# A change to a kernel

A Trainium2 kernel in raw Bass. Each change is traced through the code before it is run; then its result is given, and at the end why.

## The inputs

From the reference program:

~~~python
kernel_name = 'mk_decoder_postln_d1_seqx_r8_51ae5a'
~~~

The reference program's inputs, by name, type and shape:

~~~text
x: float32 [16, 128, 256]
ctx_512: float32 [16, 128, 64]
L0_attn_W_to_kv: float32 [64, 256]
L0_attn_W_compress: float32 [32, 64]
L0_attn_ln_gamma: float32 [32]
L0_attn_ln_beta: float32 [32]
L0_attn_W_q_comp: float32 [32, 32]
L0_attn_W_kv_comp: float32 [64, 32]
L0_attn_W_comp2lat: float32 [64, 32]
L0_attn_W_out_res: float32 [256, 64]
L0_attn_b_out_res: float32 [256]
L0_xattn_Wq: float32 [256, 256]
L0_xattn_Wkv_expand: float32 [512, 64]
L0_xattn_Wout: float32 [256, 256]
L0_ffn_rw1: float32 [256, 128]
L0_ffn_rw2: float32 [128, 8]
L0_ffn_w1: float32 [8, 256, 1024]
L0_ffn_b1: float32 [8, 1024]
L0_ffn_w2: float32 [8, 1024, 256]
L0_ffn_b2: float32 [8, 256]
~~~

## The kernel

This version passes the check below. Parts that the changes do not touch are left out, as marked.

~~~python
from contextlib import ExitStack
import numpy as np
import concourse.bass as bass
from concourse import mybir
from concourse.alu_op_type import AluOpType as ALU
ACT = mybir.ActivationFunctionType
AX = mybir.AxisListType
F32 = mybir.dt.float32
BF16 = mybir.dt.bfloat16
F16 = mybir.dt.float16
I32 = mybir.dt.int32
P = 128
B = 16
D = 256
DC = D // P
LAT = 64
CMP = 32
NS = P // CMP
NG = B // NS
H = 16
HD = D // H
HC = H // NS
E = 8
I = 1024
IC = I // P
TOP = 2
EPS = 1e-5
NEG = -1e30
SW = 2 * P
ST = SW // P
SLOT_BLOCKS = B * P * TOP // SW + E
SLOTS = SLOT_BLOCKS * SW
WARM = (0, 0, 0, 0, 0, 8, 8, 0)
def rope_tables():
    inv = (np.float32(1.0) / np.float32(10000.0) ** (np.arange(0, CMP, 2, dtype=np.float32) / np.float32(CMP))).astype(np.float32)
    fr = np.arange(P, dtype=np.float32)[:, None] * inv[None, :]
    cos = np.concatenate([np.cos(fr), np.cos(fr)], 1).T
    sin = np.concatenate([-np.sin(fr), np.sin(fr)], 1).T
    return np.tile(cos, (NS, 1)).astype(np.float32), np.tile(sin, (NS, 1)).astype(np.float32)
def build(nc, a, out, debug=False):
    with ExitStack() as ctx:
        def sb(name, shape, dt=F32):
            return ctx.enter_context(nc.sbuf_tensor(name, shape, dt))
        def sem(name):
            return ctx.enter_context(nc.semaphore(name))
        bank = [ctx.enter_context(nc.psum_tensor(f"bank{i}", [P, 512], F32)) for i in range(8)]
# ... lines 47 to 50 left out
        X = sb("X", [P, B, D])
        XT = sb("XT", [P, DC, B * P])
        spare = [w1x[:, (E - 2) * 2 * DC * I:].bitcast(F32), w2x[:, (E - 2) * 2 * IC * D:].bitcast(F32)]
        taken = [0, 0]
        def early(side, shape):
            rows, n = shape[0], int(np.prod(shape[1:]))
            v = spare[side][0:rows, taken[side]:taken[side] + n]
            taken[side] += n
            return v.rearrange("p (a b) -> p a b", a=shape[1]) if len(shape) == 3 else v
# ... lines 60 to 74 left out
        ident = sb("ident", [P, P])
# ... lines 76 to 87 left out
        wk = sb("work", [P, 11 * 512])
        def work(n, w=512):
            return wk[:, n * 512:n * 512 + w]
# ... lines 91 to 104 left out
        rmax = [sb(f"rmax{i}", [P, NS]) for i in range(2)]
        rsum = sb("rsum", [P, NS])
        rinv = sb("rinv", [P, H])
        res = sb("res", [P, D])
        SB = SLOT_BLOCKS
        xhl = wk[:, 0:B * D].bitcast(BF16).rearrange("p (b h d) -> p b h d", b=B, h=2)
        hr = [wk[:, B * D:B * D + 512], wk[:, B * D + 512:B * D + 1024]]
        rw1 = sb("rw1", [P, DC, P])
        rw2 = sb("rw2", [P, E])
        b1s = sb("b1s", [P, E * IC])
        zrow = zrow32.bitcast(BF16)
        identh = sb("identh", [P, P], F16)
        trib = sb("trib", [P, P], BF16)
# ... lines 118 to 134 left out
        RING = 4
# ... lines 136 to 141 left out
        CA = XT[:, 0, 0:4 * P].rearrange("p (b k) -> p b k", b=B)
# ... lines 143 to 150 left out
        mv = sb("mv", [P, B, 2])
        rst = sb("rst", [P, B])
# ... lines 153 to 156 left out
        const = sem("const")
# ... lines 158 to 168 left out
        xs = nc.dram_tensor("x_by_slot", (SLOTS, 2 * D), BF16).ap()
        ys = nc.dram_tensor("y_by_slot", (SLOTS, D), F32).ap()
        loads_prep = [(wtokv, a["w_to_kv"]), (wcmpT, a["w_compressT"]), (wresT, a["w_resT"]), (wc2l4, a["w_c2l4"]),
                      (gamma4, a["gamma4"]), (beta4, a["beta4"]), (wbd, a["wbd"]), (cosT, a["cos"]), (sinT, a["sin"])]
        loads_att = [(wq_raw, a["wqx"].rearrange("(c p) n -> p c n", p=P)), (wk_raw, a["wkx"]), (wv_raw, a["wvx"]),
                     (wox, a["wox"].rearrange("(c p) n -> p c n", p=P))]
        HB = B // 2
        (r_x2T, r_x2Tev, r_hT, r_gelu, r_lg, r_r, r_exp, r_tot, r_cr, r_meta, r_hi, r_split, r_zero, r_scat,
         r_ca, r_caT, r_caTev, r_ld, r_b2) = [sem("r_" + n) for n in (
            "x2T", "x2Tev", "hT", "gelu", "lg", "r", "exp", "tot", "cr", "meta", "hi", "split", "zero", "scat",
            "ca", "caT", "caTev", "ld", "b2")]
        (f_turn, f_tev, f_g1, f_gelu, f_hi, f_lo, f_g2, f_yev, f_z) = [sem("f_" + n) for n in (
            "turn", "tev", "g1", "gelu", "hi", "lo", "g2", "yev", "z")]
        f_ld = [sem("f_ld0"), sem("f_ld1")]
        f_st = [sem("f_st0"), sem("f_st1")]
        n_g = [sem(f"n_gather{i}") for i in range(RING)]
# ... lines 185 to 190 left out
        def item(half, p, u):
            if p == 0:
                base = half * (2 * DC * I) + u * I
                return stage[u], w1x[:, bass.ds(base, I)], w1x[:, bass.ds(base + DC * I, I)].bitcast(F16)
            w = w2x[:, bass.ds(half * (IC * 2 * D) + u * IC * D, IC * D)].rearrange("p (c h n) -> p c h n", c=IC // 2, h=2)
            return stage[u].rearrange("p (c n) -> p c n", c=IC // 2), w[:, :, 0, :], w[:, :, 1, :].bitcast(F16)
        @block.sync
        def _(sp):
            for t, src in loads_prep[:8]:
                sp.dma_start(t[:], src).then_inc(ld_prep, 16)
            for c in range(DC):
                sp.dma_start(XT[:, c, :], a["xT"][c * P:(c + 1) * P, :]).then_inc(ld_xT, 16)
            sp.dma_start(sinT[:], a["sin"]).then_inc(ld_prep, 16)
            sp.dma_start(X[:], a["x"].rearrange("(b p) d -> p b d", p=P)).then_inc(ld_x, 16)
# ... lines 205 to 207 left out
            for t, src in ((rw1, a["rw1"].rearrange("(c p) n -> p c n", p=P)), (rw2, a["rw2"]), (b1s, a["b1"]),
                           (zsel, a["zsel"])):
                sp.dma_start(t[:], src).then_inc(r_ld, 16)
            sp.wait_ge(r_zero, 1)
            sp.dma_start(xs.rearrange("(n p) w -> p n w", p=P), zrow.unsqueeze(1).broadcast_to([P, SB * ST, 2 * D])).then_inc(r_zero, 16)
            def load_context(b):
                sp.dma_start(ctxb[:], a["ctxT"][:, bass.ts(b, P)]).then_inc(ld_ctx, 16)
            def load(b, half, p, old):
                if old != "last":
# ... lines 217 to 236 left out
            def fload(n, half, p, old):
                if old:
                    sp.wait_ge(f_turn, n - 1)
                sp.dma_start(e_xb[p].rearrange("p (r w) -> p r w", r=ST),
                             xs[bass.ts(n, SW), :].rearrange("(r p) w -> p r w", p=P)).then_inc(f_ld[p], 16)
            def fstore(n, half, p):
                sp.wait_ge(f_yev, n + 1)
                sp.dma_start(ys[bass.ts(n, SW), :].rearrange("(r p) d -> p r d", p=P),
                             e_y[p].rearrange("p (r d) -> p r d", r=ST)).then_inc(f_st[p], 16)
# ... lines 246 to 299 left out
            def finish(b):
                pool.wait_ge(x_ve, b + 1)
                pool.tensor_tensor(out=rst[:, 0:1], in0=ve[:, 0:1], in1=neg_half[:, 0:1], op=ALU.pow).then_inc(x_rs, 1)
            def context(b):
                pool.wait_ge(x_chi, b + 1)
                pool.tensor_tensor(out=ctx_lo[:], in0=ctxb[:], in1=ctx_hi[:], op=ALU.subtract).then_inc(x_clo, 1)
            def rest(b, half, p, u):
                raw, hi, lo = item(half, p, u)
                pool.wait_ge(x_hi, 2 * b + u + 1)
                pool.tensor_tensor(out=lo, in0=raw, in1=hi, op=ALU.subtract).then_inc(x_conv, 1)
            def batch(b, p, half, where):
                if where != B - 1:
                    context(b + 1)
                rest(b, half, p, 0)
                if where not in (0, 1):
                    finish(b - 2)
                rest(b, half, p, 1)
# ... lines 317 to 339 left out
            def gather(b):
                if b >= RING:
                    pool.wait_ge(n_c2, b - RING + 1)
                for k in range(TOP):
                    pool.indirect_dma_start(yb[k][b % RING], None, ys,
                                            bass.IndirectOffsetOnAxis(ap=slotI[:, k * B + b:k * B + b + 1], axis=0)).then_inc(n_g[b % RING], 16)
# ... lines 346 to 354 left out
        def _(pe):
# ... lines 356 to 383 left out
            def scores(j):
                if j >= 2:
                    pe.wait_ge(a_sub, j - 1)
                bk = bank[j % 2]
                mm(bk[:].rearrange("p (g s) -> p g s", g=NG), identb[:], maskb[:].unsqueeze(1).broadcast_to([P, NG, P]),
                   start=True, stop=False, skip_group_check=True)
                sl = slice(CMP * j, CMP * (j + 1))
                for g in range(NG):
                    last = mm(bk[:, g * P:(g + 1) * P], qr_t[sl, g * P:(g + 1) * P], kr_t[sl, g * P:(g + 1) * P],
                              start=False, stop=(g == NG - 1), skip_group_check=True)
                last.then_inc(a_s, 1)
            def turn(j):
                pe.wait_ge(a_pn, j + 1)
                if j >= 2:
                    pe.wait_ge(a_tev, j - 1)
                for g in range(NG):
                    last = nc.tensor.transpose(bank[2 + j % 2][:, g * P:(g + 1) * P], pr[j % 2][:, g * P:(g + 1) * P], ident[:])
                last.then_inc(a_t, 1)
            def mix(j):
                pe.wait_ge(a_tev, j + 1)
                for g in range(NG):
                    b = NS * g + j
                    last = mm(bank[4][CMP * j:CMP * (j + 1), g * P:(g + 1) * P], vsb[:, b * CMP:(b + 1) * CMP],
                              pT[j % 2][:, g * P:(g + 1) * P], start=True, stop=True)
                last.then_inc(a_o, 1)
# ... lines 409 to 448 left out
            def q_proj(b, part, first):
                if first:
                    pe.wait_ge(l_tev, NS * 2)
                    pe.wait_ge(x_ws, 6)
                elif part == 0:
                    pe.wait_ge(x_klo, b)
                for n in range(part * HC // 2, (part + 1) * HC // 2):
                    dst = bank[4][:, n * P:(n + 1) * P]
                    for c in range(DC):
                        hi = x1T_hi[:, c, bass.ds(b, 1), :].rearrange("p a t -> p (a t)")
                        lo = x1T_lo[:, c, bass.ds(b, 1), :].rearrange("p a t -> p (a t)")
                        w_hi, w_lo = wq_hi[:, c, n * P:(n + 1) * P], wq_lo[:, c, n * P:(n + 1) * P]
                        mm(dst, w_hi, hi, start=(c == 0), stop=False)
                        mm(dst, w_hi, lo, start=False, stop=False)
                        last = mm(dst, w_lo, hi, start=False, stop=(c == DC - 1))
                if part == 1:
                    last.then_inc(x_q, 1)
            def k_proj(b):
                pe.wait_ge(x_clo, b + 1)
                pe.wait_ge(x_qlo, b + 1)
                c_hi, c_lo = ctx_hi[:], ctx_lo[:]
                for n in range(HC):
                    dst = bank[4][:, n * P:(n + 1) * P]
                    w_hi, w_lo = wk_hi[:, n * P:(n + 1) * P], wk_lo[:, n * P:(n + 1) * P]
                    mm(dst, w_hi, c_hi, start=True, stop=False)
                    mm(dst, w_hi, c_lo, start=False, stop=False)
                    last = mm(dst, w_lo, c_hi, start=False, stop=True)
                last.then_inc(x_k, 1)
            def v_proj(b, first):
                if not first:
                    pe.wait_ge(x_vev, b)
                c_hi, c_lo = ctx_hi[:], ctx_lo[:]
                dst = bank[5][:, 0:D]
                mm(dst, c_hi, wv_hi[:], start=True, stop=False)
                mm(dst, c_hi, wv_lo[:], start=False, stop=False)
                mm(dst, c_lo, wv_hi[:], start=False, stop=True).then_inc(x_v, 1)
            def s2(b, j, p, early):
                n = 4 * b + j
                if j == 0:
                    pe.wait_ge(x_klo, b + 1)
                if not early:
                    pe.wait_ge(x_sub, n - 1)
                bk = bank[j % 2]
                mm(bk[:].rearrange("p (g s) -> p g s", g=HC), identb[:], maskb[:].unsqueeze(1).broadcast_to([P, HC, P]),
                   start=True, stop=False, skip_group_check=True)
                sl = slice(CMP * j, CMP * (j + 1))
                for c in range(HC):
                    dst, cs = bk[:, c * P:(c + 1) * P], slice(c * P, (c + 1) * P)
                    mm(dst, q_hi[p][sl, cs], k_hi[p][sl, cs], start=False, stop=False, skip_group_check=True)
                    mm(dst, q_hi[p][sl, cs], k_lo[p][sl, cs], start=False, stop=False, skip_group_check=True)
                    last = mm(dst, q_lo[p][sl, cs], k_hi[p][sl, cs], start=False, stop=(c == HC - 1), skip_group_check=True)
                last.then_inc(x_s, 1)
            def t2(b, j, early):
                n = 4 * b + j
                pe.wait_ge(x_exp, n + 1)
                if not early:
                    pe.wait_ge(x_tev, n - 1)
                for c in range(HC):
                    last = nc.tensor.transpose(bank[2 + j % 2][:, c * P:(c + 1) * P], pr[j % 2][:, c * P:(c + 1) * P], ident[:])
                last.then_inc(x_t, 1)
            def pv2(b, j, p, first):
                n = 4 * b + j
                pe.wait_ge(x_tev, n + 1)
                if j == 0:
                    pe.wait_ge(x_vev, b + 1)
                    if not first:
                        pe.wait_ge(x_on, b)
                for c in range(HC):
                    h = NS * c + j
                    dst = bank[7][:, h * (HD + 1):(h + 1) * (HD + 1)]
                    hi, lo = pT_hi[j % 2][:, c * P:(c + 1) * P], pT_lo[j % 2][:, c * P:(c + 1) * P]
                    mm(dst, hi, v_hi[p][:, h, :], start=True, stop=False)
                    mm(dst, hi, v_lo[p][:, h, :], start=False, stop=False)
                    last = mm(dst, lo, v_hi[p][:, h, :], start=False, stop=True)
                last.then_inc(x_pv, 1)
            def oT_(b, first):
                pe.wait_ge(x_on, b + 1)
                if not first:
                    pe.wait_ge(x_r, b)
                for c in range(DC):
                    last = nc.tensor.transpose(bank[6][:, c * P:(c + 1) * P], on[:, c * P:(c + 1) * P], ident[:])
                last.then_inc(x_oT, 1)
            def wo_(b, first):
                pe.wait_ge(x_oTev, b + 1)
                for c in range(DC):
                    last = mm(bank[6][:, D:2 * D], oT2[:, c * P:(c + 1) * P], wox[:, c, :], start=(c == 0), stop=(c == DC - 1))
                last.then_inc(x_wo, 1)
            def batch(b, p, where):
                first, second, last = where == 0, where == 1, where == B - 1
                s2(b, 0, p, first)
                if not first:
                    t2(b - 1, 3, False)
                    pv2(b - 1, 2, 1 - p, False)
                if not last:
                    q_proj(b + 1, 0, False)
                s2(b, 1, p, first)
                t2(b, 0, first)
                if not first:
                    pv2(b - 1, 3, 1 - p, False)
                if not last:
                    q_proj(b + 1, 1, False)
                s2(b, 2, p, False)
                t2(b, 1, first)
                if not first:
                    oT_(b - 1, second)
                pv2(b, 0, p, first)
                if not last:
                    k_proj(b + 1)
                s2(b, 3, p, False)
                t2(b, 2, False)
                pv2(b, 1, p, first)
                if not last:
                    v_proj(b + 1, False)
                if not first:
                    wo_(b - 1, second)
            q_proj(0, 0, True)
            q_proj(0, 1, True)
            k_proj(0)
            v_proj(0, True)
            batch(0, 0, 0)
            batch(1, 1, 1)
            with pe.Fori(1, HB - 1) as i:
                batch(2 * i, 0, 2)
                batch(2 * i + 1, 1, 2)
            batch(B - 2, 0, 2)
            batch(B - 1, 1, B - 1)
            t2(B - 1, 3, False)
            pv2(B - 1, 2, 1, False)
            pv2(B - 1, 3, 1, False)
            oT_(B - 1, False)
            wo_(B - 1, False)
            for g in range(NG):
                for h in range(2):
                    n = 2 * g + h
                    pe.wait_ge(x_x2, 2 * n + 2)
                    if n >= 2:
                        pe.wait_ge(r_x2Tev, n - 1)
                    for u in range(2):
                        b = 2 * n + u
                        for c in range(DC):
                            last = nc.tensor.transpose(bank[n % 2][:, (u * DC + c) * P:(u * DC + c + 1) * P],
                                                       X[:, b, c * P:(c + 1) * P], ident[:])
                    last.then_inc(r_x2T, 1)
                if g == 0:
                    pe.wait_ge(r_ld, 64)
                pe.wait_ge(r_x2Tev, 2 * g + 2)
                if g >= 2:
                    pe.wait_ge(r_gelu, g - 1)
                for c in range(DC):
                    last = mm(bank[2 + g % 2][:], rw1[:, c, :], XT[:, c, g * 512:(g + 1) * 512], start=(c == 0), stop=(c == DC - 1))
                last.then_inc(r_hT, 1)
                pe.wait_ge(r_gelu, g + 1)
                for u in range(NG):
                    b = NG * g + u
                    last = mm(bank[4][:, b * E:(b + 1) * E], hr[g % 2][:, u * P:(u + 1) * P], rw2[:], start=True, stop=True)
            last.then_inc(r_lg, 1)
            pe.wait_ge(r_tot, 1)
            pe.wait_ge(r_cr, 5)
            mm(bank[5][:, 0:3 * P], onesb[:], Mb, start=True, stop=True).then_inc(r_tot, 1)
            mm(bank[6][:, 0:P], trib[:], Mb[:, 2 * P:3 * P], start=True, stop=True).then_inc(r_tot, 1)
            pe.wait_ge(r_ca, 1)
            for q in range(4):
                last = nc.tensor.transpose(bank[7][:, q * P:(q + 1) * P], CA[:, 4 * q:4 * q + 4, :].rearrange("p b k -> p (b k)"), ident[:])
            last.then_inc(r_caT, 1)
            def turn(n, half, p, early):
                pe.wait_ge(f_ld[p], 16 * (half + 1))
                if not early:
                    pe.wait_ge(f_tev, n)
                for part in range(2):
                    dt, one = ((BF16, identb), (F16, identh))[part]
                    for c in range(DC):
                        for r in range(ST):
                            last = nc.tensor.transpose(
                                bank[6][:].bitcast(dt)[:, ((part * DC + c) * ST + r) * P:((part * DC + c) * ST + r + 1) * P],
                                e_xb[p].bitcast(dt)[:, (r * 2 + part) * D + c * P:(r * 2 + part) * D + (c + 1) * P], one[:])
                last.then_inc(f_turn, 1)
# ... lines 625 to 654 left out
            def expert(n):
                return pe.value_load(bexp[0:1, bass.ds(n, 1)], min_val=0, max_val=E - 1)
            pe.wait_ge(r_meta, 1)
            pe.wait_ge(r_caTev, 1)
            pe.wait_ge(x_conv, 2 * B)
            r_up, r_down = pe.alloc_register("expert_up"), pe.alloc_register("expert_down")
            def two(n, half, first):
                e_n = pe.snap(r_up, min_val=0, max_val=E - 1)
                e_before = pe.snap(r_down, min_val=0, max_val=E - 1)
                up(n, e_n, 1, False)
                turn(n + 1, half, 0, False)
                down(n - 1, e_before, 0, first)
                e_next = expert(n + 1)
                up(n + 1, e_next, 0, False)
                turn(n + 2, half, 1, False)
                down(n, e_n, 1, first)
                pe.reg_load(r_up, bexp[0:1, bass.ds(n + 2, 1)])
                pe.reg_mov(r_down, e_next)
# ... lines 673 to 692 left out
        def _(act):
            A = nc.scalar.activation
            act.wait_ge(p1, 4)
            A(csq, bank[3][:], ACT.Square).then_inc(s1, 1)
            act.wait_ge(p1, 5)
            A(chatT, bank[4][:], ACT.Copy).then_inc(s1, 1)
            act.wait_ge(p1, 10)
            A(vsb.rearrange("p (b d) -> p b d", d=CMP), bank[7][:].rearrange("p (b d) -> p b d", d=CMP), ACT.Copy).then_inc(s1, 1)
            def exps(j):
                act.wait_ge(a_sub, j + 1)
                if j >= 2:
                    act.wait_ge(a_t, j - 1)
                A(pr[j % 2], sc[j % 2], ACT.Exp, scale=float(CMP) ** -0.5).then_inc(a_exp, 1)
            def tev(j):
                act.wait_ge(a_t, j + 1)
                if j >= 2:
                    act.wait_ge(a_o, j - 1)
                A(pT[j % 2], bank[2 + j % 2][:], ACT.Copy).then_inc(a_tev, 1)
            exps(0)
            exps(1)
# ... lines 713 to 727 left out
            def e2(b, j, early):
                n = 4 * b + j
                act.wait_ge(x_sub, n + 1)
                if not early:
                    act.wait_ge(x_t, n - 1)
                A(pr[j % 2], sc[j % 2], ACT.Exp, scale=float(HD) ** -0.5).then_inc(x_exp, 1)
            def tev2(b, j, early):
                n = 4 * b + j
                act.wait_ge(x_t, n + 1)
                if not early:
                    act.wait_ge(x_pv, n - 1)
                A(pT_hi[j % 2], bank[2 + j % 2][:], ACT.Copy).then_inc(x_thi, 1)
            def q_part(b, p):
                act.wait_ge(x_q, b + 1)
                A(q_hi[p], bank[4][:], ACT.Copy).then_inc(x_qhi, 1)
            def k_part(b, p):
                act.wait_ge(x_k, b + 1)
                A(k_hi[p], bank[4][:], ACT.Copy).then_inc(x_khi, 1)
            def v_part(b, p):
                act.wait_ge(x_v, b + 1)
                A(v_hi[p][:, :, 0:HD], bank[5][:, 0:D].rearrange("p (h d) -> p h d", h=H), ACT.Copy).then_inc(x_vhi, 1)
            def context(b, old):
                act.wait_ge(ld_ctx, 16 * (b + 1))
                if old:
                    act.wait_ge(x_v, b)
                A(ctx_hi[:], ctxb[:], ACT.Copy).then_inc(x_chi, 1)
            def part(b, half, p, u):
                raw, hi, _lo = item(half, p, u)
                act.wait_ge(ld_st[u], 16 * (b + 1))
                A(hi, raw, ACT.Copy).then_inc(x_hi, 1)
            def batch(b, half, p, where):
                first, last = where == 0, where == B - 1
                if not first:
                    tev2(b - 1, 3, False)
                e2(b, 0, first)
                if not last:
                    context(b + 1, True)
                part(b, half, p, 0)
                tev2(b, 0, first)
                e2(b, 1, first)
                if not last:
                    q_part(b + 1, 1 - p)
                tev2(b, 1, first)
                e2(b, 2, False)
                if not last:
                    k_part(b + 1, 1 - p)
                tev2(b, 2, False)
                e2(b, 3, False)
                if not last:
                    v_part(b + 1, 1 - p)
                part(b, half, p, 1)
            act.wait_ge(const, 7)
            context(0, False)
            q_part(0, 0)
            k_part(0, 0)
            v_part(0, 0)
            batch(0, 0, 0, 0)
            batch(1, 0, 1, 1)
            with act.Fori(1, HB - 1) as i:
                batch(2 * i, i, 0, 2)
                batch(2 * i + 1, i, 1, 2)
            batch(B - 2, HB - 1, 0, 2)
            batch(B - 1, HB - 1, 1, B - 1)
            tev2(B - 1, 3, False)
            for g in range(NG):
                for h in range(2):
                    n = 2 * g + h
                    act.wait_ge(r_x2T, n + 1)
                    for u in range(2):
                        b = 2 * n + u
                        last = A(XT[:, :, b * P:(b + 1) * P],
                                 bank[n % 2][:, u * D:(u + 1) * D].rearrange("p (c t) -> p c t", c=DC), ACT.Copy)
                    last.then_inc(r_x2Tev, 1)
                act.wait_ge(r_hT, g + 1)
                A(hr[g % 2], bank[2 + g % 2][:], ACT.Gelu).then_inc(r_gelu, 1)
            for g in range(NG):
                A(xhl[:, NG * g:NG * (g + 1), 0, :], X[:, NG * g:NG * (g + 1), :], ACT.Copy).then_inc(r_hi, 1)
            act.wait_ge(r_r, 2)
            A(t_probs, t_probs, ACT.Exp).then_inc(r_exp, 1)
            act.wait_ge(r_caT, 1)
            A(caT, bank[7][:], ACT.Copy).then_inc(r_caTev, 1)
            def fgelu(n, early):
                e = act.value_load(bexp[0:1, bass.ds(n, 1)], min_val=0, max_val=E - 1)
                for m in range(IC):
                    if m % 2 == 0:
                        act.wait_ge(f_g1, 4 * n + 1 + m // 2)
                    if m % (IC // 2) == 0 and not early:
                        act.wait_ge(f_lo, 2 * n - 1 + m // (IC // 2))
                    last = A(e_h[:, m * SW:(m + 1) * SW], bank[m // 2][:, (m % 2) * SW:(m % 2 + 1) * SW], ACT.Gelu,
                             bias=b1s[:, bass.ds(e * IC + m, 1)])
                    if m % 2 == 1:
                        last.then_inc(f_gelu, 1)
            act.wait_ge(r_meta, 1)
            fgelu(0, True)
            with act.Fori(1, SB) as n:
                fgelu(n, False)
        @block.vector
        def _(dve):
            V = nc.vector
# ... lines 827 to 831 left out
            dve.wait_ge(v1, 2)
            V.tensor_scalar(wcm[:], wcm[:], 1.0 / CMP, None, ALU.mult).then_inc(v1, 1)
            dve.wait_ge(v1, 3)
            V.tensor_tensor(out=wcc[:], in0=wcp, in1=wcm[:].unsqueeze(2).broadcast_to([P, DC, CMP]), op=ALU.subtract).then_inc(v1, 1)
            V.tensor_scalar(wbds[:], wbd[:], gamma4[:, 0:1], None, ALU.mult).then_inc(v1, 1)
            dve.wait_ge(p1, 3)
            V.tensor_copy(G4, bank[1][:, 0:D]).then_inc(v1, 1)
# ... lines 839 to 841 left out
            dve.wait_ge(v1, 8)
            V.tensor_scalar(var[:], ss[:], 1.0 / CMP, EPS, ALU.mult, ALU.add).then_inc(v1, 1)
            dve.wait_ge(g1, 2)
            V.tensor_tensor(out=chat.rearrange("p (b k) -> p b k", b=B), in0=bank[3][:].rearrange("p (b k) -> p b k", b=B),
                            in1=rstd[:].unsqueeze(2).broadcast_to([P, B, CMP]), op=ALU.mult).then_inc(v1, 1)
            def rot(bk, bkr, n, dst, tick):
                g3 = lambda t: t.rearrange("p (g s) -> p g s", g=NG)
                dve.wait_ge(p1, tick)
                V.scalar_tensor_tensor(out=g3(rope_a), in0=g3(bank[bkr][:]), scalar=bqkv[:, n + 1:n + 2],
                                       in1=sinT[:].unsqueeze(1).broadcast_to([P, NG, P]), op0=ALU.add, op1=ALU.mult).then_inc(v1, 1)
                V.scalar_tensor_tensor(out=g3(dst), in0=g3(bank[bk][:]), scalar=bqkv[:, n:n + 1],
                                       in1=cosT[:].unsqueeze(1).broadcast_to([P, NG, P]), op0=ALU.add, op1=ALU.mult).then_inc(v1, 1)
            rot(0, 1, 0, qr_t, 7)
            dve.wait_ge(v1, 12)
# ... lines 856 to 862 left out
            def soft(j):
                dve.wait_ge(a_s, j + 1)
                V.tensor_reduce(rmax[j % 2][:], four(bank[j % 2][:]), AX.X, ALU.max).then_inc(a_mx, 1)
                dve.wait_ge(a_mx, j + 1)
                if j >= 2:
                    dve.wait_ge(a_exp, j - 1)
                V.tensor_tensor(out=four(sc[j % 2]), in0=four(bank[j % 2][:]), in1=rmax[j % 2][:].unsqueeze(2).broadcast_to([P, 4, P]),
                                op=ALU.subtract).then_inc(a_sub, 1)
            def norm(j):
                dve.wait_ge(a_exp, j + 1)
                V.tensor_reduce(rsum[:], four(pr[j % 2]), AX.X, ALU.add).then_inc(a_sum, 1)
                dve.wait_ge(a_sum, j + 1)
                V.reciprocal(rinv[:, 0:4], rsum[:]).then_inc(a_inv, 1)
                dve.wait_ge(a_inv, j + 1)
                V.tensor_tensor(out=four(pr[j % 2]), in0=four(pr[j % 2]), in1=rinv[:, 0:4].unsqueeze(2).broadcast_to([P, 4, P]),
                                op=ALU.mult).then_inc(a_pn, 1)
# ... lines 879 to 886 left out
            def x1T_rest(j):
                for n in (2 * j, 2 * j + 1):
                    dve.wait_ge(l_thi, n + 1)
                    for u in range(2):
                        b = NS * (2 * (n % 2) + u) + j
                        last = V.tensor_tensor(out=x1T_lo[:, :, b, :], in0=bank[5 + n % 3][:, u * D:(u + 1) * D].rearrange("p (c t) -> p c t", c=DC),
                                               in1=x1T_hi[:, :, b, :], op=ALU.subtract)
                    last.then_inc(l_tev, 1)
            dve.wait_ge(g1, 1)
            for j in range(NS):
# ... lines 897 to 905 left out
                for g in range(NG):
                    dve.wait_ge(l_st, NG * j + g + 1)
                    V.bn_aggr(mv[:, NG * j + g, :], st6[:, NG * j + g, :]).then_inc(l_ag, 1)
                dve.wait_ge(l_ag, NG * (j + 1))
                sl = slice(NG * j, NG * (j + 1))
                V.tensor_scalar(ve[:, sl], mv[:, sl, 1], EPS, None, ALU.add).then_inc(l_ve, 1)
                dve.wait_ge(l_rs, j + 1)
                for g in range(NG):
                    k, b = NG * j + g, NS * g + j
                    V.tensor_scalar(X[:, b, :], X[:, b, :], mv[:, k, 0:1], rst[:, k:k + 1], ALU.subtract, ALU.mult).then_inc(l_x1, 1)
                if j > 0:
                    x1T_rest(j - 1)
            x1T_rest(NS - 1)
            def soft2(b, j, early):
                n = 4 * b + j
                dve.wait_ge(x_s, n + 1)
                V.tensor_reduce(rmax[j % 2][:], four(bank[j % 2][:]), AX.X, ALU.max).then_inc(x_mx, 1)
                dve.wait_ge(x_mx, n + 1)
                if not early:
                    dve.wait_ge(x_exp, n - 1)
                V.tensor_tensor(out=four(sc[j % 2]), in0=four(bank[j % 2][:]), in1=rmax[j % 2][:].unsqueeze(2).broadcast_to([P, 4, P]),
                                op=ALU.subtract).then_inc(x_sub, 1)
            def q_rest(b, p):
                dve.wait_ge(x_qhi, b + 1)
                V.tensor_tensor(out=q_lo[p], in0=bank[4][:], in1=q_hi[p], op=ALU.subtract).then_inc(x_qlo, 1)
            def k_rest(b, p):
                dve.wait_ge(x_khi, b + 1)
                V.tensor_tensor(out=k_lo[p], in0=bank[4][:], in1=k_hi[p], op=ALU.subtract).then_inc(x_klo, 1)
            def v_rest(b, p):
                dve.wait_ge(x_vhi, b + 1)
                V.tensor_tensor(out=v_lo[p][:, :, 0:HD], in0=bank[5][:, 0:D].rearrange("p (h d) -> p h d", h=H),
                                in1=v_hi[p][:, :, 0:HD], op=ALU.subtract).then_inc(x_vev, 1)
            def p_rest(b, j):
                dve.wait_ge(x_thi, 4 * b + j + 1)
                V.tensor_tensor(out=pT_lo[j % 2], in0=bank[2 + j % 2][:], in1=pT_hi[j % 2], op=ALU.subtract).then_inc(x_tev, 1)
            def norm2(b, first):
                dve.wait_ge(x_pv, 4 * (b + 1))
                o = bank[7][:, 0:H * (HD + 1)].rearrange("p (h d) -> p h d", h=H)
                V.reciprocal(rinv[:], o[:, :, HD]).then_inc(x_rv, 1)
                dve.wait_ge(x_rv, b + 1)
                if not first:
                    dve.wait_ge(x_oT, b)
                V.tensor_tensor(out=on[:, 0:D].rearrange("p (h d) -> p h d", h=H), in0=o[:, :, 0:HD],
                                in1=rinv[:].unsqueeze(2).broadcast_to([P, H, HD]), op=ALU.mult).then_inc(x_on, 1)
            def oTev(b):
                dve.wait_ge(x_oT, b + 1)
                V.tensor_copy(oT2, bank[6][:, 0:D]).then_inc(x_oTev, 1)
            def stats2(b):
                x = X[:, bass.ds(b, 1), :].rearrange("p a d -> p (a d)")
                dve.wait_ge(x_wo, b + 1)
                V.tensor_tensor(out=res[:], in0=bank[6][:, D:2 * D], in1=x, op=ALU.add).then_inc(x_r, 1)
                dve.wait_ge(x_r, b + 1)
                V.bn_stats(st6[:, 0, :], res[:]).then_inc(x_st, 1)
                dve.wait_ge(const, 7)
                dve.wait_ge(x_st, b + 1)
                V.bn_aggr(mv[:, 0, :], st6[:, 0, :]).then_inc(x_ag, 1)
                dve.wait_ge(x_ag, b + 1)
                V.tensor_scalar(ve[:, 0:1], mv[:, 0, 1:2], EPS, None, ALU.add).then_inc(x_ve, 1)
            def x2_(b):
                x = X[:, bass.ds(b, 1), :].rearrange("p a d -> p (a d)")
                dve.wait_ge(x_rs, b + 1)
                V.tensor_scalar(x, res[:], mv[:, 0, 0:1], rst[:, 0:1], ALU.subtract, ALU.mult).then_inc(x_x2, 1)
            def batch(b, p, where):
                first, second, last = where == 0, where == 1, where == B - 1
                soft2(b, 0, first)
                if not first:
                    p_rest(b - 1, 3)
                if not (first or second):
                    stats2(b - 2)
                soft2(b, 1, first)
                p_rest(b, 0)
                if not first:
                    norm2(b - 1, second)
                if not last:
                    q_rest(b + 1, 1 - p)
                soft2(b, 2, False)
                p_rest(b, 1)
                if not first:
                    oTev(b - 1)
                if not (first or second):
                    x2_(b - 2)
                if not last:
                    k_rest(b + 1, 1 - p)
                soft2(b, 3, False)
                p_rest(b, 2)
                if not last:
                    v_rest(b + 1, 1 - p)
            q_rest(0, 0)
            k_rest(0, 0)
            v_rest(0, 0)
            batch(0, 0, 0)
            batch(1, 1, 1)
            with dve.Fori(1, HB - 1) as i:
                batch(2 * i, 0, 2)
                batch(2 * i + 1, 1, 2)
            batch(B - 2, 0, 2)
            batch(B - 1, 1, B - 1)
            p_rest(B - 1, 3)
            stats2(B - 2)
            x2_(B - 2)
            norm2(B - 1, False)
            oTev(B - 1)
# ... lines 1008 to 1010 left out
            def ch(ins):
                step[0] += 1
                ins.then_inc(r_r, 1)
                dve.wait_ge(r_r, step[0])
            e3 = lambda t: t.rearrange("p (b e) -> p b e", b=B)
            be = lambda t: t.unsqueeze(2).broadcast_to([P, B, E])
            eb = lambda t: t.unsqueeze(1).broadcast_to([P, B, E])
            dve.wait_ge(r_lg, 1)
            ch(V.tensor_reduce(t_mx, e3(bank[4][:, 0:P]), AX.X, ALU.max))
            ch(V.tensor_tensor(out=e3(t_probs), in0=e3(bank[4][:, 0:P]), in1=be(t_mx), op=ALU.subtract))
            for g in range(NG):
                dve.wait_ge(r_hi, g + 1)
                V.tensor_tensor(out=xhl[:, NG * g:NG * (g + 1), 1, :].bitcast(F16), in0=X[:, NG * g:NG * (g + 1), :],
                                in1=xhl[:, NG * g:NG * (g + 1), 0, :], op=ALU.subtract).then_inc(r_split, 1)
            dve.wait_ge(r_exp, 1)
            ch(V.tensor_reduce(t_mx, e3(t_probs), AX.X, ALU.add))
            ch(V.reciprocal(t_inv, t_mx))
            ch(V.tensor_tensor(out=e3(t_probs), in0=e3(t_probs), in1=be(t_inv), op=ALU.mult))
            def top(w, M, n):
                ch(V.tensor_reduce(w, e3(t_probs), AX.X, ALU.max))
                ch(V.tensor_tensor(out=e3(t_tmp), in0=e3(t_probs), in1=be(w), op=ALU.is_equal))
                dve.wait_ge(r_cr, 5)
                ch(V.tensor_tensor(out=e3(t_score), in0=e3(t_tmp), in1=eb(rank8[:]), op=ALU.mult))
                ch(V.tensor_reduce(t_pk, e3(t_score), AX.X, ALU.max))
                ch(V.tensor_tensor(out=e3(M), in0=e3(t_score), in1=be(t_pk), op=ALU.is_equal))
                ch(V.tensor_copy(Mb[:, n * P:(n + 1) * P], M))
            top(t_w1, t_M1, 0)
            ch(V.scalar_tensor_tensor(out=t_probs, in0=t_M1, scalar=-2.0, in1=t_probs, op0=ALU.mult, op1=ALU.add))
            top(t_w2, t_M2, 1)
            V.tensor_tensor(out=Mb[:, 2 * P:3 * P], in0=t_M1, in1=t_M2, op=ALU.add).then_inc(r_tot, 1)
            dve.wait_ge(r_tot, 3)
            tot = bank[5]
            te = lambda t: t.rearrange("p (b e) -> p e b", b=B)
# ... lines 1044 to 1088 left out
            def xTev(n, p):
                dve.wait_ge(f_turn, n + 1)
                V.tensor_copy(e_xT[p].bitcast(U16), bank[6][:].bitcast(U16)).then_inc(f_tev, 1)
            def split(n, p, early):
                half = IC * SW // 2
                for h in range(2):
                    dve.wait_ge(f_gelu, 4 * n + 2 * h + 2)
                    if not early:
                        dve.wait_ge(f_g2, n - 1)
                    sl = slice(h * half, (h + 1) * half)
                    V.tensor_copy(e_hi[p][:, sl], e_h[:, sl]).then_inc(f_hi, 1)
                    dve.wait_ge(f_hi, 2 * n + h + 1)
                    V.tensor_tensor(out=e_lo[p][:, sl], in0=e_h[:, sl], in1=e_hi[p][:, sl], op=ALU.subtract).then_inc(f_lo, 1)
            def yev(n, half, p, early):
                dve.wait_ge(f_g2, n + 1)
                if not early:
                    dve.wait_ge(f_st[p], 16 * half)
                V.tensor_copy(e_y[p], bank[4 + p][:]).then_inc(f_yev, 1)
            def fstep(n, half, p):
                xTev(n + 1, 1 - p)
                split(n, p, False)
                yev(n - 1, half, 1 - p, False)
# ... lines 1111 to 1151 left out
def kernel(**inputs):
# ... lines 1153 to 1155 left out
    def arr(name):
        return np.asarray(inputs[name])
# ... lines 1158 to 1165 left out
    def strips(w):
        y = np.zeros((w.shape[0], H, CMP), np.float32)
        y[:, :, :HD] = w.reshape(w.shape[0], H, HD)
        return y.reshape(w.shape[0], H * CMP)
    wxkv = arr("L0_xattn_Wkv_expand")
    cos, sin = rope_tables()
    host = {
        "x": x, "xT": x.T, "ctxT": arr("ctx_512").reshape(B * P, LAT).T,
        "w_to_kv": arr("L0_attn_W_to_kv"), "w_compressT": arr("L0_attn_W_compress").T,
        "w_resT": arr("L0_attn_W_out_res").T, "w_c2l4": np.tile(arr("L0_attn_W_comp2lat"), (1, NS)),
        "gamma4": np.tile(arr("L0_attn_ln_gamma"), NS)[:, None], "beta4": np.tile(arr("L0_attn_ln_beta"), NS)[:, None],
# ... lines 1177 to 1189 left out
    for name, v in host.items():
        v = np.ascontiguousarray(v)
        arrays[f"in_{name}"] = v
        args[name] = nc.dram_tensor(f"in_{name}", v.shape, _mybir.dt.from_np(v.dtype), kind="ExternalInput").ap()
    out = nc.dram_tensor("out_x", (B * P, D), F32, kind="ExternalOutput").ap()
# ... lines 1195 to 1198 left out
~~~

## The check

Each version is built for the chip and then run in the instruction-level simulator with its race detector on. The run must end, and the outputs must be finite and agree with the reference within bounds. A version can fail by a data race, a semaphore race, a deadlock, NaN or inf, wrong values, a read of memory that it has not written, or a refusal by the build. The simulator fills memory that was never written with NaN and refuses most reads of bytes that still belong to an earlier tile.

## Change 1, to the kernel above

~~~diff
--- before.py
+++ after.py
@@ -108,7 +108,6 @@
         res = sb("res", [P, D])
         SB = SLOT_BLOCKS
         xhl = wk[:, 0:B * D].bitcast(BF16).rearrange("p (b h d) -> p b h d", b=B, h=2)
-        hr = [wk[:, B * D:B * D + 512], wk[:, B * D + 512:B * D + 1024]]
         rw1 = sb("rw1", [P, DC, P])
         rw2 = sb("rw2", [P, E])
         b1s = sb("b1s", [P, E * IC])
@@ -173,9 +172,9 @@
         loads_att = [(wq_raw, a["wqx"].rearrange("(c p) n -> p c n", p=P)), (wk_raw, a["wkx"]), (wv_raw, a["wvx"]),
                      (wox, a["wox"].rearrange("(c p) n -> p c n", p=P))]
         HB = B // 2
-        (r_x2T, r_x2Tev, r_hT, r_gelu, r_lg, r_r, r_exp, r_tot, r_cr, r_meta, r_hi, r_split, r_zero, r_scat,
+        (r_x, r_x2T, r_x2Tev, r_hev, r_hT, r_gelu, r_lg, r_r, r_exp, r_tot, r_cr, r_meta, r_hi, r_split, r_zero, r_scat,
          r_ca, r_caT, r_caTev, r_ld, r_b2) = [sem("r_" + n) for n in (
-            "x2T", "x2Tev", "hT", "gelu", "lg", "r", "exp", "tot", "cr", "meta", "hi", "split", "zero", "scat",
+            "x", "x2T", "x2Tev", "hev", "hT", "gelu", "lg", "r", "exp", "tot", "cr", "meta", "hi", "split", "zero", "scat",
             "ca", "caT", "caTev", "ld", "b2")]
         (f_turn, f_tev, f_g1, f_gelu, f_hi, f_lo, f_g2, f_yev, f_z) = [sem("f_" + n) for n in (
             "turn", "tev", "g1", "gelu", "hi", "lo", "g2", "yev", "z")]
@@ -474,9 +473,11 @@
                     mm(dst, w_hi, c_lo, start=False, stop=False)
                     last = mm(dst, w_lo, c_hi, start=False, stop=True)
                 last.then_inc(x_k, 1)
-            def v_proj(b, first):
+            def v_proj(b, first, routed):
                 if not first:
                     pe.wait_ge(x_vev, b)
+                if routed:
+                    pe.wait_ge(r_hev, b - 3)
                 c_hi, c_lo = ctx_hi[:], ctx_lo[:]
                 dst = bank[5][:, 0:D]
                 mm(dst, c_hi, wv_hi[:], start=True, stop=False)
@@ -521,15 +522,29 @@
                     mm(dst, hi, v_lo[p][:, h, :], start=False, stop=False)
                     last = mm(dst, lo, v_hi[p][:, h, :], start=False, stop=True)
                 last.then_inc(x_pv, 1)
-            def oT_(b, first):
+            def oT_(b, first, routed):
                 pe.wait_ge(x_on, b + 1)
                 if not first:
                     pe.wait_ge(x_r, b)
+                if routed:
+                    pe.wait_ge(r_x2Tev, b - 1)
                 for c in range(DC):
                     last = nc.tensor.transpose(bank[6][:, c * P:(c + 1) * P], on[:, c * P:(c + 1) * P], ident[:])
                 last.then_inc(x_oT, 1)
-            def wo_(b, first):
+            def x2_turn(b):
+                pe.wait_ge(x_x2, b + 1)
+                for c in range(DC):
+                    last = nc.tensor.transpose(bank[6][:, c * P:(c + 1) * P], res[:, c * P:(c + 1) * P], ident[:])
+                return last
+            def hidden(b):
+                pe.wait_ge(r_x2Tev, b + 1)
+                for c in range(DC):
+                    last = mm(bank[5][:, D:D + P], rw1[:, c, :], XT[:, c, bass.ts(b, P)], start=(c == 0), stop=(c == DC - 1))
+                last.then_inc(r_hT, 1)
+            def wo_(b, first, turned):
                 pe.wait_ge(x_oTev, b + 1)
+                if turned:
+                    x2_turn(b - 1)
                 for c in range(DC):
                     last = mm(bank[6][:, D:2 * D], oT2[:, c * P:(c + 1) * P], wox[:, c, :], start=(c == 0), stop=(c == DC - 1))
                 last.then_inc(x_wo, 1)
@@ -547,10 +562,13 @@
                     pv2(b - 1, 3, 1 - p, False)
                 if not last:
                     q_proj(b + 1, 1, False)
+                if where >= 3:
+                    pe.wait_ge(x_vev, b + 1)
+                    hidden(b - 3)
                 s2(b, 2, p, False)
                 t2(b, 1, first)
                 if not first:
-                    oT_(b - 1, second)
+                    oT_(b - 1, second, where >= 3)
                 pv2(b, 0, p, first)
                 if not last:
                     k_proj(b + 1)
@@ -558,50 +576,43 @@
                 t2(b, 2, False)
                 pv2(b, 1, p, first)
                 if not last:
-                    v_proj(b + 1, False)
+                    v_proj(b + 1, False, where >= 3)
                 if not first:
-                    wo_(b - 1, second)
+                    wo_(b - 1, second, where >= 2)
             q_proj(0, 0, True)
             q_proj(0, 1, True)
             k_proj(0)
-            v_proj(0, True)
+            v_proj(0, True, False)
+            pe.wait_ge(r_ld, 64)
             batch(0, 0, 0)
             batch(1, 1, 1)
-            with pe.Fori(1, HB - 1) as i:
-                batch(2 * i, 0, 2)
-                batch(2 * i + 1, 1, 2)
-            batch(B - 2, 0, 2)
+            batch(2, 0, 2)
+            batch(3, 1, 3)
+            with pe.Fori(2, HB - 1) as i:
+                batch(2 * i, 0, 3)
+                batch(2 * i + 1, 1, 3)
+            batch(B - 2, 0, 3)
             batch(B - 1, 1, B - 1)
             t2(B - 1, 3, False)
             pv2(B - 1, 2, 1, False)
             pv2(B - 1, 3, 1, False)
-            oT_(B - 1, False)
-            wo_(B - 1, False)
-            for g in range(NG):
-                for h in range(2):
-                    n = 2 * g + h
-                    pe.wait_ge(x_x2, 2 * n + 2)
-                    if n >= 2:
-                        pe.wait_ge(r_x2Tev, n - 1)
-                    for u in range(2):
-                        b = 2 * n + u
-                        for c in range(DC):
-                            last = nc.tensor.transpose(bank[n % 2][:, (u * DC + c) * P:(u * DC + c + 1) * P],
-                                                       X[:, b, c * P:(c + 1) * P], ident[:])
-                    last.then_inc(r_x2T, 1)
-                if g == 0:
-                    pe.wait_ge(r_ld, 64)
-                pe.wait_ge(r_x2Tev, 2 * g + 2)
-                if g >= 2:
-                    pe.wait_ge(r_gelu, g - 1)
-                for c in range(DC):
-                    last = mm(bank[2 + g % 2][:], rw1[:, c, :], XT[:, c, g * 512:(g + 1) * 512], start=(c == 0), stop=(c == DC - 1))
-                last.then_inc(r_hT, 1)
+            hidden(B - 3)
+            oT_(B - 1, False, True)
+            wo_(B - 1, False, True)
+            pe.wait_ge(r_hev, B - 2)
+            hidden(B - 2)
+            def logits(g):
                 pe.wait_ge(r_gelu, g + 1)
-                for u in range(NG):
-                    b = NG * g + u
-                    last = mm(bank[4][:, b * E:(b + 1) * E], hr[g % 2][:, u * P:(u + 1) * P], rw2[:], start=True, stop=True)
-            last.then_inc(r_lg, 1)
+                for b in range(NG * g, NG * (g + 1)):
+                    last = mm(bank[4][:, b * E:(b + 1) * E], XT[:, 0, b * P:(b + 1) * P], rw2[:], start=True, stop=True)
+                return last
+            for g in range(NG - 1):
+                logits(g)
+            pe.wait_ge(x_r, B)
+            x2_turn(B - 1).then_inc(r_x2T, 1)
+            pe.wait_ge(r_hev, B - 1)
+            hidden(B - 1)
+            logits(NG - 1).then_inc(r_lg, 1)
             pe.wait_ge(r_tot, 1)
             pe.wait_ge(r_cr, 5)
             mm(bank[5][:, 0:3 * P], onesb[:], Mb, start=True, stop=True).then_inc(r_tot, 1)
@@ -751,6 +762,21 @@
                 if old:
                     act.wait_ge(x_v, b)
                 A(ctx_hi[:], ctxb[:], ACT.Copy).then_inc(x_chi, 1)
+            def keep_x2(b):
+                act.wait_ge(const, 7)
+                act.wait_ge(x_x2, b + 1)
+                A(X[:, bass.ds(b, 1), :].rearrange("p a d -> p (a d)"), res[:], ACT.Copy).then_inc(r_x, 1)
+            def x2T_out(b, tail):
+                act.wait_ge(const, 7)
+                if tail:
+                    act.wait_ge(r_x2T, 1)
+                else:
+                    act.wait_ge(x_wo, b + 2)
+                A(XT[:, :, bass.ts(b, P)], bank[6][:, 0:D].rearrange("p (c t) -> p c t", c=DC), ACT.Copy).then_inc(r_x2Tev, 1)
+            def hidden_out(b):
+                act.wait_ge(const, 7)
+                act.wait_ge(r_hT, b + 1)
+                A(XT[:, 0, bass.ts(b, P)], bank[5][:, D:D + P], ACT.Copy).then_inc(r_hev, 1)
             def part(b, half, p, u):
                 raw, hi, _lo = item(half, p, u)
                 act.wait_ge(ld_st[u], 16 * (b + 1))
@@ -771,11 +797,17 @@
                 e2(b, 2, False)
                 if not last:
                     k_part(b + 1, 1 - p)
+                if where >= 3:
+                    hidden_out(b - 3)
                 tev2(b, 2, False)
                 e2(b, 3, False)
                 if not last:
                     v_part(b + 1, 1 - p)
+                if where >= 2:
+                    keep_x2(b - 2)
                 part(b, half, p, 1)
+                if where >= 2:
+                    x2T_out(b - 2, False)
             act.wait_ge(const, 7)
             context(0, False)
             q_part(0, 0)
@@ -783,25 +815,34 @@
             v_part(0, 0)
             batch(0, 0, 0, 0)
             batch(1, 0, 1, 1)
-            with act.Fori(1, HB - 1) as i:
-                batch(2 * i, i, 0, 2)
-                batch(2 * i + 1, i, 1, 2)
-            batch(B - 2, HB - 1, 0, 2)
+            batch(2, 1, 0, 2)
+            batch(3, 1, 1, 3)
+            with act.Fori(2, HB - 1) as i:
+                batch(2 * i, i, 0, 3)
+                batch(2 * i + 1, i, 1, 3)
+            batch(B - 2, HB - 1, 0, 3)
             batch(B - 1, HB - 1, 1, B - 1)
             tev2(B - 1, 3, False)
-            for g in range(NG):
-                for h in range(2):
-                    n = 2 * g + h
-                    act.wait_ge(r_x2T, n + 1)
-                    for u in range(2):
-                        b = 2 * n + u
-                        last = A(XT[:, :, b * P:(b + 1) * P],
-                                 bank[n % 2][:, u * D:(u + 1) * D].rearrange("p (c t) -> p c t", c=DC), ACT.Copy)
-                    last.then_inc(r_x2Tev, 1)
-                act.wait_ge(r_hT, g + 1)
-                A(hr[g % 2], bank[2 + g % 2][:], ACT.Gelu).then_inc(r_gelu, 1)
-            for g in range(NG):
+            hidden_out(B - 3)
+            def gelu(g):
+                act.wait_ge(r_hev, NG * (g + 1))
+                A(XT[:, 0, g * 512:(g + 1) * 512], XT[:, 0, g * 512:(g + 1) * 512], ACT.Gelu).then_inc(r_gelu, 1)
+            def x2_part(g):
+                act.wait_ge(r_x, NG * (g + 1))
                 A(xhl[:, NG * g:NG * (g + 1), 0, :], X[:, NG * g:NG * (g + 1), :], ACT.Copy).then_inc(r_hi, 1)
+            keep_x2(B - 2)
+            for g in range(NG - 1):
+                gelu(g)
+            x2T_out(B - 2, False)
+            hidden_out(B - 2)
+            x2_part(0)
+            x2_part(1)
+            keep_x2(B - 1)
+            x2T_out(B - 1, True)
+            hidden_out(B - 1)
+            gelu(NG - 1)
+            x2_part(2)
+            x2_part(3)
             act.wait_ge(r_r, 2)
             A(t_probs, t_probs, ACT.Exp).then_inc(r_exp, 1)
             act.wait_ge(r_caT, 1)
@@ -950,8 +991,10 @@
             def oTev(b):
                 dve.wait_ge(x_oT, b + 1)
                 V.tensor_copy(oT2, bank[6][:, 0:D]).then_inc(x_oTev, 1)
-            def stats2(b):
+            def stats2(b, kept=True):
                 x = X[:, bass.ds(b, 1), :].rearrange("p a d -> p (a d)")
+                if kept:
+                    dve.wait_ge(r_x2Tev, b)
                 dve.wait_ge(x_wo, b + 1)
                 V.tensor_tensor(out=res[:], in0=bank[6][:, D:2 * D], in1=x, op=ALU.add).then_inc(x_r, 1)
                 dve.wait_ge(x_r, b + 1)
@@ -962,16 +1005,15 @@
                 dve.wait_ge(x_ag, b + 1)
                 V.tensor_scalar(ve[:, 0:1], mv[:, 0, 1:2], EPS, None, ALU.add).then_inc(x_ve, 1)
             def x2_(b):
-                x = X[:, bass.ds(b, 1), :].rearrange("p a d -> p (a d)")
                 dve.wait_ge(x_rs, b + 1)
-                V.tensor_scalar(x, res[:], mv[:, 0, 0:1], rst[:, 0:1], ALU.subtract, ALU.mult).then_inc(x_x2, 1)
+                V.tensor_scalar(res[:], res[:], mv[:, 0, 0:1], rst[:, 0:1], ALU.subtract, ALU.mult).then_inc(x_x2, 1)
             def batch(b, p, where):
                 first, second, last = where == 0, where == 1, where == B - 1
                 soft2(b, 0, first)
                 if not first:
                     p_rest(b - 1, 3)
-                if not (first or second):
-                    stats2(b - 2)
+                if where >= 2:
+                    stats2(b - 2, where >= 3)
                 soft2(b, 1, first)
                 p_rest(b, 0)
                 if not first:
@@ -995,10 +1037,12 @@
             v_rest(0, 0)
             batch(0, 0, 0)
             batch(1, 1, 1)
-            with dve.Fori(1, HB - 1) as i:
-                batch(2 * i, 0, 2)
-                batch(2 * i + 1, 1, 2)
-            batch(B - 2, 0, 2)
+            batch(2, 0, 2)
+            batch(3, 1, 3)
+            with dve.Fori(2, HB - 1) as i:
+                batch(2 * i, 0, 3)
+                batch(2 * i + 1, 1, 3)
+            batch(B - 2, 0, 3)
             batch(B - 1, 1, B - 1)
             p_rest(B - 1, 3)
             stats2(B - 2)
~~~

### Trace

1. The diff in order.
 - `hr` goes; it was wk floats 4096 to 5119.
 - New semaphores `r_x` and `r_hev`; names and strings line up, 21 each.
 - PE: `v_proj` and `oT_` gain waits. New `x2_turn` (res to bank 6 [0:D]) and `hidden` (XT to bank 5 [D:D+P]). `wo_` may call `x2_turn`. Loops are peeled to `Fori(2, HB - 1)`. The tail uses XT[:,0] for logits.
 - ACT: new `keep_x2` (res to X), `x2T_out` (bank 6 to XT), `hidden_out` (bank 5 to XT[:,0]) and in-place `gelu`. `x2_part` runs earlier.
 - DVE: `stats2` waits on `r_x2Tev`; `x2_` writes `res` in place; loops are peeled.

2. Is `res` overwritten too soon? `x2_(b)` increments `x_x2` to b+1; PE `x2_turn(b)` and ACT `keep_x2(b)` both wait for b+1. The next writer, `stats2(b+1)`, waits `r_x2Tev` ≥ b+1, given by `x2T_out(b)`. That one waited `x_wo` ≥ b+2, which follows `x2_turn(b)` inside `wo_(b + 1)` on PE, where matmuls complete in program order. `keep_x2(b)` precedes `x2T_out(b)` on ACT, a strict FIFO. In batch 2, `stats2(0, False)` has no earlier reader. In batch 3, `stats2(1)` waits for 1. Closed.

3. Are X readers ordered? `stats2(b)` reads X[b] and `keep_x2(b)` writes it after `x_x2` ≥ b+1, later on DVE. `x2_part(g)` waits `r_x` ≥ 4(g+1). DVE's split reads X after `r_hi` ≥ g+1, so it is behind the ACT writes. The removed DVE write of X leaves no printed reader that relied on `x_x2` for it.

4. Bank 6, steady batch b:
 - `stats2(b-2)` reads [D:2D].
 - `oT_(b-1)` waits `x_r` ≥ b-1 and `r_x2Tev` ≥ b-2, so both that DVE read and ACT's `x2T_out(b-3)` are over.
 - `oTev(b-1)` reads [0:D]; `wo_` waits `x_oTev` ≥ b, then `x2_turn(b-2)` overwrites [0:D], then the wo matmuls write [D:2D] and `x_wo` reaches b.
 - `x2T_out(b-2)` waits `x_wo` ≥ b.

 Could ACT's read meet DVE's `stats2(b-1)` read of the same bank? The Trainium skill's PSUM page counts read against read as a collision. `dve.wait_ge(r_x2Tev, b)`, with argument b-1, requires `x2T_out(b-2)` to be finished. Ordered. Numbers for b=3: `oT_(2)` waits `r_x2Tev` ≥ 1 and `stats2(1)` waits 1; both come from `x2T_out(0)` in ACT batch 2.

5. Bank 5. In batch b, `hidden(b-3)` follows `pe.wait_ge(x_vev, b + 1)`, so `v_rest(b)` has read V of b. `v_proj(b+1)` waits `r_hev` ≥ b-2, given by `hidden_out(b-3)`. In batch 15 there is no `v_proj`: may `hidden(13)` overwrite bank 5 before `hidden_out(12)` has read it? `hidden(13)` waits `r_x2Tev` ≥ 14, from `x2T_out(13)`, which is after `hidden_out(12)` in ACT's batch 15. Ordered. `hidden(14)` waits `r_hev` ≥ 14 and `hidden(15)` waits 15.

6. `start=True` clears written bits for the whole bank, on the 32-partition quadrants that the matmul writes. In banks 5 and 6 each group is issued without another group between its matmuls: `v_proj` three in a row, `hidden` two, `wo_` two after the transposes. No open group loses its bits.

7. Deadlock, middle batch b=6. PE's `hidden(3)` needs `r_x2Tev` 4 from ACT batch 5's end, which needs `x_wo` 5 from PE's `wo_(4)` in batch 5. That needs `x_x2` ≥ 4, from `x2_(3)` in DVE batch 5; `x2_(3)` needs Pool's `finish(3)`, between the two `rest` calls of Pool batch 5, and ACT's `part(...,0)` stands early. `stats2(4)` in DVE batch 6 also needs `r_x2Tev` 4. ACT's `part(b,...,1)` before `x2T_out` waits on a stage load whose waits are partly left out; nothing printed ties it to `x_wo`. `v_proj(7)` needs `r_hev` 4 from `hidden_out(3)`, placed before `tev2(6,2)` and needing only `hidden(3)`, already issued. No cycle.

8. Tail. `pv2(15,3)` needs `tev2(15,3)`, after ACT's `x2T_out(13)`, which needs `x_wo` 15 from PE batch 15: met. DVE `stats2(14)` needs `r_x2Tev` 14: met. `oT_(15)` needs `x_r` 15 and `x_on` 16. `wo_(15)` turns x2 of 14 after `x_x2` 15, giving `x_wo` 16. ACT's `keep_x2(14)` and gelu 0 to 2 need `r_hev` 12: met. `x2T_out(14)` gives 15, then `hidden(14)`, `hidden_out(14)`. The calls for `stats2(B-1)` and `x2_(B-1)` are in left-out lines; with the default `kept` the wait is 15, met. `x2_turn(15)` follows `x_r` 16 and `x_x2` 16; `r_x2T` becomes 1; `x2T_out(15)` gives 16; `hidden(15)`, `hidden_out(15)` give `r_hev` 16; `gelu(3)`, `logits(3)`, `r_lg`. It ends.

9. XT contents. Block b of XT gets x2T, is read by `hidden(b)` (`r_hT`), then XT[:,0] gets the hidden row, then Gelu behind `r_hev`, then logits behind `r_gelu`. All `rw1.T @ x2T`, Gelu, and `rw2` terms match the old arithmetic. `rw1` and `rw2` are covered by `pe.wait_ge(r_ld, 64)`, four loads of 16. `CA` in XT[:,0] is used after `r_lg`.

10. Does anything else live in XT during attention? The definitions of `x1T_hi` and `x1T_lo` are left out; together they need 16 KiB, the size of XT. If they lie block by block (the 4-D index `[:, c, b, :]` fits), block b is last read by `q_proj(b)` in batch b-1 and `x2T_out(b)` writes in batch b+2: safe. A hi-half/lo-half placement would put `x2T_out(3)` on blocks 6 and 7 before `q_proj(7)`. No printed line shows either, so this stays a risk and not a finding.

11. `x2_part(0)` and `(1)` write wk floats 0 to 2047 before `x2_(15)` is required. ACT has then passed `x_wo` ≥ 16, so PE's attention reads, and DVE's `p_rest`, `norm2` and `oTev`, are finished. DVE's remaining work uses `res`, `mv`, `ve`, `st6` and `rst`; where `st6` and `ve` lie is left out.

12. Operand legality: fp32 transposes from SBUF to PSUM, ACT Copy from PSUM to SBUF, `bank[5][:, D:D + P]` ending at column 384, `bass.ts` of b-3 with i ≥ 2 giving block 1 or more. All sit within bounds. Logits write bank 4 after `k_rest(15)` has read it (`x_klo` waited for in `s2`).

13. Weighing. Every printed hand-over closes. The riskiest new access is the early write of XT during attention, with the bank 6 [0:D] read second; the latter is closed by `dve.wait_ge(r_x2Tev, b)` and the routed wait in `oT_`. The forecast is that the version passes, with residual doubt over the unseen aliases of XT.

Verdict before the run: it passes the check (chance of passing: 80 in 100).

### Result

The version passed the check.

## Why change 1 passed

A near version failed with a data race:

~~~text
PsumBankConflict: PSUM bank conflict (core 0): Activation READ(bank6) and the earlier DVE READ(bank6) both use PSUM bank 6, partitions 0-31, and nothing orders them: the earlier instruction is DVE instruction #484 and engine Activation is only synchronized with DVE instructions through #483.
Prior Instruction I-6260 : DVE TensorTensor wait:S[x_wo]>=16 out=[dt.float32@res_set:[[256, 128], [1, 256]]] in=[dt.float32@bank6_set+256:[[512, 128], [1, 256]], dt.float32@X_set+3840:[[4096, 128], [1, 256]]] op=AluOpType.add  update:S[x_r]++1
[cut]
~~~

From that version to this one:

~~~diff
--- before.py
+++ after.py
@@ -764,7 +764,9 @@
                 A(ctx_hi[:], ctxb[:], ACT.Copy).then_inc(x_chi, 1)
             def keep_x2(b):
+                act.wait_ge(const, 7)
                 act.wait_ge(x_x2, b + 1)
                 A(X[:, bass.ds(b, 1), :].rearrange("p a d -> p (a d)"), res[:], ACT.Copy).then_inc(r_x, 1)
             def x2T_out(b, tail):
+                act.wait_ge(const, 7)
                 if tail:
                     act.wait_ge(r_x2T, 1)
@@ -773,4 +775,5 @@
                 A(XT[:, :, bass.ts(b, P)], bank[6][:, 0:D].rearrange("p (c t) -> p c t", c=DC), ACT.Copy).then_inc(r_x2Tev, 1)
             def hidden_out(b):
+                act.wait_ge(const, 7)
                 act.wait_ge(r_hT, b + 1)
                 A(XT[:, 0, bass.ts(b, P)], bank[5][:, D:D + P], ACT.Copy).then_inc(r_hev, 1)
@@ -992,5 +995,5 @@
                 x = X[:, bass.ds(b, 1), :].rearrange("p a d -> p (a d)")
                 if kept:
-                    dve.wait_ge(r_x, b)
+                    dve.wait_ge(r_x2Tev, b)
                 dve.wait_ge(x_wo, b + 1)
                 V.tensor_tensor(out=res[:], in0=bank[6][:, D:2 * D], in1=x, op=ALU.add).then_inc(x_r, 1)
~~~

The place most easily broken is bank 6. `wo_` issues `x2_turn(b - 1)` into `[0:D]` and then the output product into `[D:2 * D]`, and one increment of `x_wo` releases two readers: ACT's `x2T_out(b - 1)` and DVE's `stats2(b)`. Both wait for `x_wo` to reach b+1, so that semaphore orders neither against the other.

The near version gated `stats2(b)` with `dve.wait_ge(r_x, b)`. `keep_x2(b - 1)` meets that wait, and it comes before `x2T_out(b - 1)` on ACT. The gate protects `res` against the `keep_x2` read but leaves the bank 6 reads loose. The message shows it at the last block: DVE #484 (I-6260), with `S[x_wo]>=16` and `X_set+3840`, is `stats2(15)`. The Activation read is likely `x2T_out(14)`, since the message does not print that instruction.

`dve.wait_ge(r_x2Tev, b)` takes the count from the bank 6 read itself, and by ACT's queue order it still covers `keep_x2`. The tail's `x2T_out(15)` is ordered the other way, by PE's `pe.wait_ge(x_r, B)` before `r_x2T`.

The deciding rule comes from the message and agrees with the Trainium skill's PSUM page: two engines in one bank and quadrant collide even when both only read disjoint columns. The chip was not run.

The trace in hindsight. The forecast was right. Step 4 decided it: it asked whether ACT's bank 6 read could meet the `stats2(b-1)` read, and closed that with `dve.wait_ge(r_x2Tev, b)`, the very line that the near version lacked. One detail of step 8 is false: it lists `keep_x2(14)` among the calls that need `r_hev` 12, but that call waits for `x_x2` 15, and only the gelu calls wait for `r_hev`; both waits are met, so its conclusion stands. The other counts of steps 5, 7 and 8 hold: `v_proj(7)` needs `r_hev` 4, `stats2(14)` needs `r_x2Tev` 14, and `hidden(15)` needs `r_hev` 15. Step 8 took `stats2(B-1)` from left-out lines; I-6260 shows that such an instruction exists in the near version. Steps 7, 10 and 11 also rested on left-out lines, for the stage loads and for what shares XT and the small tiles. The pass settles those doubts in the simulator, without showing the layout.

To carry over. When a change makes a second engine read a PSUM bank and quadrant on the same semaphore count as an existing reader, check that one read waits, directly or through another engine, for an increment made by the other read itself or by a later compute instruction or drain of that engine, not by an earlier instruction of that engine; disjoint columns do not help.
